# A change to a kernel

A Trainium2 kernel in raw Bass. Each change is traced through the code before it is run; then its result is given, and at the end why.

## The inputs

The reference program's inputs, by name, type and shape:

~~~text
x: float32 [128, 64, 128]
adj: float32 [128, 64, 64]
L0_gnn_W1: float32 [128, 64]
L0_gnn_b1: float32 [128]
L0_gnn_W2: float32 [128, 128]
L0_gnn_b2: float32 [128]
L0_gnn_Wa: float32 [128, 128]
L0_gnn_Wd1: float32 [128, 128]
L0_gnn_bd1: float32 [128]
L0_gnn_Wd2: float32 [128, 128]
L0_gnn_bd2: float32 [128]
L1_gnn_W: float32 [128, 128]
L1_gnn_b_lin: float32 [128]
L1_gnn_att_w1: float32 [128, 256]
L1_gnn_att_b1: float32 [128]
L1_gnn_att_w2: float32 [1, 128]
L1_gnn_att_b2: float32 [1]
L1_gnn_mlp_w1: float32 [128, 256]
L1_gnn_mlp_b1: float32 [128]
L1_gnn_mlp_w2: float32 [128, 128]
L1_gnn_mlp_b2: float32 [128]
L2_gnn_W: float32 [128, 128]
L2_gnn_b: float32 [128]
L3_gnn_W_msg: float32 [256, 128]
L3_gnn_W_upd: float32 [256, 128]
~~~

## The kernel

This version passes the check below.

~~~python
from contextlib import ExitStack
import concourse.bass as bass
import numpy as np
from concourse import mybir
F32 = mybir.dt.float32
I32 = mybir.dt.int32
ALU = mybir.AluOpType
ACT = mybir.ActivationFunctionType
AX = mybir.AxisListType.X
P = 128
GRAPHS, NODES = 128, 64
NG = 64
CUTOFF = 5.0
TILES = GRAPHS // 2
PAIRS = NODES * NODES
BANK = 512
GT = 8
GROUPS = TILES // GT
GB = GT * P // BANK
CHAINS = 8 // (2 * GB)
LN2 = float(np.log(2.0))
OFFSETS = np.linspace(0.0, CUTOFF, NG, dtype=np.float32)
COEFF = float(np.float32(-0.5) / ((OFFSETS[1] - OFFSETS[0]) * (OFFSETS[1] - OFFSETS[0])))
EXP_CAP = 2.0 ** 60
MIN_NORM = 1e-15
MAX_NORM = 1.0 - 0.004
ONE_LESS = 1.0 - 1e-7
SMALL_SQ = 1.0 / 64
LN_EPS = 1e-5
class Chain:
    def __init__(self, nc, sem, name, apart):
        self.nc, self.sem, self.done, self.apart = nc, sem(name), 0, apart
        self.signals = {"load": sem(name + "_load"), "store": sem(name + "_store")}
        self.signalled = {"load": 0, "store": 0}
        self.steps = None
    def step(self, engine, emit):
        if self.steps is not None:
            self.steps.append((engine, emit))
            return
        if self.done:
            engine.wait_ge(self.sem, self.done)
        emit().then_inc(self.sem, 1)
        self.done += 1
    def transfer(self, kind, pairs, wait=True):
        signal, sp = self.signals[kind], self.nc.sync
        self.signalled[kind] += 16 * len(pairs)
        upto = self.signalled[kind]
        def go():
            for dst, src in pairs:
                sp.dma_start(dst, src).then_inc(signal, 16)
            if wait:
                sp.wait_ge(signal, self.total(kind, upto))
                sp.sem_inc(self.apart, 1)
            return sp.nop()
        self.step(sp, go)
    def through(self, kind):
        signal, sp, upto = self.signals[kind], self.nc.sync, self.signalled[kind]
        def go():
            sp.wait_ge(signal, self.total(kind, upto))
            sp.sem_inc(self.apart, 1)
            return sp.nop()
        self.step(sp, go)
    def total(self, kind, upto):
        if self.steps is None:
            return upto
        return self.turn * (self.signalled[kind] - self.before[kind]) + upto
def loop_together(nc, turns, chains, body):
    with nc.Fori(0, turns) as turn:
        for n, c in enumerate(chains):
            c.turn, c.steps, c.before = turn, [], dict(c.signalled)
            body(turn, n)
        per = len(chains[0].steps)
        for k in range(per):
            for c in chains:
                engine, emit = c.steps[k]
                engine.wait_ge(c.sem, turn * per + (c.done + k))
                if engine is nc.sync:
                    engine.sem_inc(c.apart, 1)
                emit().then_inc(c.sem, 1)
    for c in chains:
        c.done += turns * per
        c.steps = None
        for kind in c.signalled:
            c.signalled[kind] = c.before[kind] + turns * (c.signalled[kind] - c.before[kind])
def build(nc, t, out):
    V, A, PE, GP, SP = nc.vector, nc.scalar, nc.tensor, nc.gpsimd, nc.sync
    ctx = ExitStack()
    with ctx:
        def sem(name):
            return ctx.enter_context(nc.semaphore(name))
        def sb(name, shape, dt=F32, where=ctx):
            return where.enter_context(nc.sbuf_tensor(name, shape, dt))
        def dram(name, shape):
            return nc.dram_tensor(name, shape, F32, kind="Internal").ap()
        PS = ctx.enter_context(nc.psum_tensor("PS", [P, 8, BANK], F32))
        def tiles(ap):
            return ap.rearrange("(t p) d -> p t d", p=P)
        x_in = tiles(t["x"].rearrange("b n d -> (b n) d"))
        x_out = tiles(out.rearrange("b n d -> (b n) d"))
        adj_pairs = t["adj"].rearrange("b i j -> b (i j)")
        adj_rows = tiles(t["adj"].rearrange("b i j -> (b i) j"))
        adjT_rows = tiles(t["adjT"].rearrange("b j i -> (b j) i"))
        adj_sq = dram("adj_sq", [GRAPHS, PAIRS])
        x1_d = dram("x1_d", [GRAPHS * NODES, P])
        h_d = dram("h_d", [GRAPHS * NODES, P])
        hw_d = dram("hw_d", [GRAPHS * NODES, P])
        hs_d = dram("hs_d", [GRAPHS * NODES, P])
        att_d = dram("att_d", [GRAPHS * NODES, NODES])
        apart = sem("apart")
        chains = [Chain(nc, sem, f"chain_{n}", apart) for n in range(CHAINS)]
        cur = [chains[0], 0]
        def v(emit): cur[0].step(V, emit)
        def a(emit): cur[0].step(A, emit)
        def pe(emit): cur[0].step(PE, emit)
        def gp(emit): cur[0].step(GP, emit)
        def together(body):
            def one(turn, n):
                cur[0], cur[1] = chains[n], n
                body(turn * CHAINS + n, n)
            loop_together(nc, GROUPS // CHAINS, chains, one)
            cur[0], cur[1] = chains[0], 0
        def load(pairs): cur[0].transfer("load", pairs)
        def store(pairs, wait=False): cur[0].transfer("store", pairs, wait)
        def stored(): cur[0].through("store")
        def const(name, shape):
            return sb(name, shape)
        W = {n: const("w_" + n, [P, P]) for n in
             ("WaT", "W2T", "Wd1T", "Wd2T", "WT", "Wm1LT", "Wm1RT", "Wm2T", "Wg", "Wmsg_s", "Wmsg_r", "Wub", "WsT", "WrT")}
        WrlT = const("WrlT", [P, 2 * P])
        W3 = const("W3", [P, 3 * P])
        W1pad = const("W1pad", [P, 2, P])
        w2sel = const("w2sel", [P, 64])
        cols = {n: const("c_" + n, [P, 1]) for n in
                ("b1", "b1l", "b2", "bd1", "bd1l", "att_b1", "mlp_b1", "att_w2", "att_b2", "off", "hb2")}
        rows = {n: const("r_" + n, [P, P]) for n in ("bd2", "hb", "mlp_b2", "L2_b")}
        ident = const("ident", [P, P])
        ones = const("ones", [P, NODES])
        big = sb("big", [P, TILES * P])
        rfT = big
        x2_all = const("x2_all", [P, TILES])
        cs_all = const("cs_all", [P, TILES])
        smalls = [const(f"small{n}", [P, 30, GT]) for n in range(CHAINS)]
        tmpc = const("tmpc", [P, 8])
        off_i = sb("off_i", [P, 1], I32)
        gp(lambda: GP.memset(ident[:], 0.0))
        gp(lambda: GP.affine_select(out=ident[:], in_=ident[:], compare_op=ALU.not_equal, fill=1.0,
                                    base=0, pattern=[[-1, P]], channel_multiplier=1))
        gp(lambda: GP.memset(ones[:], 1.0))
        gp(lambda: GP.memset(W1pad[:], 0.0))
        gp(lambda: GP.memset(w2sel[:], 0.0))
        gp(lambda: GP.iota(off_i[0:NG, :], [[0, 1]], base=0, channel_multiplier=1))
        gp(lambda: GP.iota(off_i[NG:P, :], [[0, 1]], base=0, channel_multiplier=1))
        def column(ap):
            return ap.rearrange("(p o) -> p o", o=1)
        def across(ap):
            return ap.rearrange("(o n) -> o n", o=1).broadcast_to([P, ap.shape[0]])
        load([
            (W["WaT"][:], t["WaT"]), (W["W2T"][:], t["W2T"]), (W["Wd1T"][:], t["Wd1T"]),
            (W["Wd2T"][:], t["Wd2T"]), (W["WT"][:], t["WT"]), (W["Wm2T"][:], t["Wm2T"]),
            (W["Wm1LT"][:], t["Wm1T"][0:P, :]), (W["Wm1RT"][:], t["Wm1T"][P:2 * P, :]),
            (W["Wg"][:], t["L2_gnn_W"]),
            (W["Wmsg_s"][:], t["L3_gnn_W_msg"][0:P, :]), (W["Wmsg_r"][:], t["L3_gnn_W_msg"][P:2 * P, :]),
            (W["Wub"][:], t["L3_gnn_W_upd"][P:2 * P, :]), (W3[:, P:2 * P], t["L3_gnn_W_upd"][0:P, :]),
            (WrlT[:, 0:P], t["WattT"][P:2 * P, :]), (WrlT[:, P:2 * P], t["WattT"][0:P, :]),
            (W1pad[0:NG, 0, :], t["W1T"]), (W1pad[NG:P, 1, :], t["W1T"]),
            (cols["b1"][:], column(t["L0_gnn_b1"])), (cols["b2"][:], column(t["L0_gnn_b2"])),
            (cols["bd1"][:], column(t["L0_gnn_bd1"])), (cols["att_b1"][:], column(t["L1_gnn_att_b1"])),
            (cols["mlp_b1"][:], column(t["L1_gnn_mlp_b1"])),
            (cols["att_w2"][:], t["L1_gnn_att_w2"].rearrange("o p -> p o")),
            (cols["att_b2"][:], across(t["L1_gnn_att_b2"])),
            (rows["bd2"][:], across(t["L0_gnn_bd2"])), (rows["hb"][:], across(t["L1_gnn_b_lin"])),
            (rows["mlp_b2"][:], across(t["L1_gnn_mlp_b2"])), (rows["L2_b"][:], across(t["L2_gnn_b"])),
        ])
        v(lambda: V.tensor_copy(w2sel[:, 32:33], cols["att_w2"][:]))
        v(lambda: V.tensor_copy(cols["off"][:], off_i[:]))
        v(lambda: V.tensor_scalar(cols["off"][:], cols["off"][:], -CUTOFF, 1.0 / (NG - 1), ALU.mult, ALU.mult))
        v(lambda: V.tensor_scalar(cols["b1l"][:], cols["b1"][:], -LN2, None, ALU.add))
        v(lambda: V.tensor_scalar(cols["bd1l"][:], cols["bd1"][:], -LN2, None, ALU.add))
        v(lambda: V.tensor_scalar(cols["att_b2"][:], cols["att_b2"][:], 0.5, None, ALU.mult))
        pe(lambda: PE.transpose(PS[:, 0, 0:P], W["Wmsg_s"][:], ident[:]))
        pe(lambda: PE.transpose(PS[:, 1, 0:P], W["Wmsg_r"][:], ident[:]))
        v(lambda: V.tensor_copy(W["WsT"][:], PS[:, 0, 0:P]))
        v(lambda: V.tensor_copy(W["WrT"][:], PS[:, 1, 0:P]))
        pe(lambda: PE.matmul(PS[:, 0, 0:P], W["WsT"][:], W["Wub"][:], start=True, stop=True))
        pe(lambda: PE.matmul(PS[:, 1, 0:P], W["WrT"][:], W["Wub"][:], start=True, stop=True))
        v(lambda: V.tensor_copy(W3[:, 0:P], PS[:, 0, 0:P]))
        v(lambda: V.tensor_copy(W3[:, 2 * P:3 * P], PS[:, 1, 0:P]))
        def ts(o, i, s1, op0, s2=None, op1=None):
            if op1 is None:
                v(lambda: V.tensor_scalar(o, i, s1, None, op0))
            else:
                v(lambda: V.tensor_scalar(o, i, s1, s2, op0, op1))
        def tt(o, x, y, op):
            v(lambda: V.tensor_tensor(o, x, y, op))
        def stt(o, x, s, y, op0, op1):
            v(lambda: V.scalar_tensor_tensor(o, x, s, y, op0, op1))
        def recip(o, i):
            v(lambda: V.reciprocal(o, i))
        def act(o, i, f, scale=1.0, bias=0.0):
            a(lambda: A.activation(o, i, f, bias=bias, scale=scale))
        def rsum(o, i):
            v(lambda: V.tensor_reduce(o, i, AX, ALU.add))
        def series(o, q):
            ts(o, q, 1.0 / 11, ALU.mult)
            for d in (9, 7, 5, 3):
                stt(o, o, 1.0 / d, q, ALU.add, ALU.mult)
            ts(o, o, 1.0, ALU.add)
        def artanh_over(o, q, z, ratio, m, w):
            act(w, ratio, ACT.Ln)
            ts(m, z, 0.1, ALU.max)
            recip(m, m)
            stt(w, w, 0.5, m, ALU.mult, ALU.mult)
            series(o, q)
            tt(w, w, o, ALU.subtract)
            ts(m, q, SMALL_SQ, ALU.is_ge)
            tt(w, w, m, ALU.mult)
            tt(o, o, w, ALU.add)
        def artanh(o, z, q, ratio, m, w):
            ts(m, z, -1.0, ALU.mult, 1.0, ALU.add)
            recip(m, m)
            stt(ratio, z, 1.0, m, ALU.add, ALU.mult)
            tt(q, z, z, ALU.mult)
            artanh_over(o, q, z, ratio, m, w)
            tt(o, o, z, ALU.mult)
        with ExitStack() as c0:
            sq = sb("sq0", [P, P], where=c0)
            tt(sq[:], rows["hb"][:], rows["hb"][:], ALU.mult)
            rsum(tmpc[:, 0:1], sq[:])
            act(tmpc[:, 1:2], tmpc[:, 0:1], ACT.Sqrt)
            ts(tmpc[:, 1:2], tmpc[:, 1:2], MIN_NORM, ALU.max)
            recip(tmpc[:, 2:3], tmpc[:, 1:2])
            act(tmpc[:, 3:4], tmpc[:, 1:2], ACT.Tanh)
            ts(tmpc[:, 3:4], tmpc[:, 3:4], MAX_NORM, ALU.min)
            tt(tmpc[:, 3:4], tmpc[:, 3:4], tmpc[:, 2:3], ALU.mult)
            ts(rows["hb"][:], rows["hb"][:], tmpc[:, 3:4], ALU.mult)
            tt(sq[:], rows["hb"][:], rows["hb"][:], ALU.mult)
            rsum(cols["hb2"][:], sq[:])
            ad = sb("ad", [P, PAIRS], where=c0)
            load([(ad[:], adj_pairs)])
            tt(ad[:], ad[:], ad[:], ALU.mult)
            store([(adj_sq, ad[:])], wait=True)
        def bc(col):
            return col.unsqueeze(2).broadcast_to([P, GT, P])
        def brow(row):
            return row[:].unsqueeze(1).broadcast_to([P, GT, P])
        def flat(buf):
            return buf[:].rearrange("p t d -> p (t d)")
        def S(n):
            return smalls[cur[1]][:, n, :]
        def place(n, width=P):
            first = (2 * cur[1] + n) * GB
            return PS[:, first:first + GB * width // P, :].rearrange("p b (t d) -> p (b t) d", d=width)
        def columns(n):
            return place(n).rearrange("p t d -> p (t d)")
        def norm_relu(X, XC, SQ, H, extra=None):
            rsum(S(0), X[:])
            ts(S(0), S(0), 1.0 / P, ALU.mult)
            tt(XC[:], X[:], bc(S(0)), ALU.subtract)
            squares(S(1), XC, SQ)
            ts(S(1), S(1), 1.0 / P, ALU.mult, LN_EPS, ALU.add)
            act(S(1), S(1), ACT.Sqrt)
            recip(S(1), S(1))
            if extra is not None:
                tt(S(1), S(1), extra, ALU.mult)
            stt(H[:], XC[:], 0.0, bc(S(1)), ALU.max, ALU.mult)
        def turn_tiles(SRC, n, DST):
            to = place(n)
            def go():
                for k in range(GT):
                    last = PE.transpose(to[:, k, :], SRC[:, k, :], ident[:])
                return last
            pe(go)
            act(flat(DST), columns(n), ACT.Copy)
        def wide(at, parts):
            to = columns(at)
            def go():
                for c in range(GB):
                    for n, (w, cols_of) in enumerate(parts):
                        last = PE.matmul(to[:, c * BANK:(c + 1) * BANK], w, cols_of(c),
                                         start=n == 0, stop=n == len(parts) - 1)
                return last
            pe(go)
        def half(buf):
            return lambda c: flat(buf)[:, c * BANK:(c + 1) * BANK]
        def per_tile(n, lhs, rhs, width=P):
            region = place(n, width)
            def go():
                for k in range(GT):
                    last = PE.matmul(region[:, k, :], lhs(k), rhs(k), start=True, stop=True)
                return last
            pe(go)
            return region
        def ssp(o, i, bias, bias_l):
            act(o, i, ACT.Exp, bias=bias)
            ts(o, o, EXP_CAP, ALU.min)
            act(o, o, ACT.Ln, scale=0.5, bias=half_col[:])
            stt(o, i, bias_l, o, ALU.add, ALU.max)
        half_col = const("half_col", [P, 1])
        v(lambda: V.memset(half_col[:], 0.5))
        def squares(o, X, SQ):
            act(SQ[:], X[:], ACT.Square)
            rsum(o, SQ[:])
        def gtt(o, x, y, op):
            gp(lambda: GP.tensor_tensor(o, x, y, op))
        def buffers(names, tag, where, width=P):
            return [[sb(f"{n}{tag}{c}", [P, GT, width], where=where) for n in names] for c in range(CHAINS)]
        with ExitStack() as c1:
            bufs = buffers(("X", "XC", "SQ", "H", "HT"), "1", c1)
            def prepare(g, n):
                X, XC, SQ, H, HT = bufs[n]
                load([(X[:], x_in[:, bass.ds(g * GT, GT), :])])
                norm_relu(X, XC, SQ, H)
                turn_tiles(H, 0, HT)
                wide(1, [(W["WaT"][:], half(HT))])
                act(rfT[:, bass.ds(g * (GT * P), GT * P)], columns(1), ACT.Copy)
            for c in chains[1:]:
                c.step(SP, lambda: SP.nop())
            together(prepare)
        nc.all_engine_barrier()
        yT = sb("yT", [P, TILES * P])
        with ExitStack() as c2:
            filter_stage(nc, c2, PS, apart, adj_pairs, adj_sq, rfT, yT, W1pad, W["W2T"], cols, half_col)
        nc.all_engine_barrier()
        U = big[:, 0:TILES * NODES].rearrange("p (t j) -> p t j", j=NODES)
        VT = big[:, TILES * NODES:].rearrange("p (t j) -> p t j", j=NODES)
        VP = sb("VP", [P, TILES, NODES])
        with ExitStack() as c3:
            bufs = buffers(("X", "XC", "SQ", "H", "HT", "MX"), "3", c3)
            pair_bufs = buffers(("y2", "a1", "den", "n1", "q", "z", "m", "w", "T", "oy"), "q", c3, NODES)
            def between(g, n):
                X, XC, SQ, H, HT, MX = bufs[n]
                y2, a1, den, n1, q, z, m, w, T, oy = (x[:] for x in pair_bufs[n])
                nodes = bass.ds(g * GT, GT)
                load([(X[:], x_in[:, nodes, :])])
                to = columns(0)
                pe(lambda: [PE.matmul(to[:, c * BANK:(c + 1) * BANK], W["Wd1T"][:],
                                      yT[:, bass.ds(g * (GT * P) + c * BANK, BANK)],
                                      start=True, stop=True) for c in range(GB)][-1])
                ssp(flat(HT), columns(0), cols["bd1"][:], cols["bd1l"][:])
                y3 = per_tile(1, lambda k: HT[:, k, :], lambda k: W["Wd2T"][:])
                tt(X[:], y3, X[:], ALU.add)
                gtt(X[:], X[:], brow(rows["bd2"]), ALU.add)
                store([(tiles(x1_d)[:, nodes, :], X[:])])
                norm_relu(X, XC, SQ, H)
                turn_tiles(H, 0, HT)
                squares(S(2), H, SQ)
                mx = per_tile(1, lambda k: HT[:, k, :], lambda k: W["WT"][:])
                act(MX[:], mx, ACT.Copy)
                squares(S(3), MX, SQ)
                gtt(SQ[:], MX[:], brow(rows["hb"]), ALU.mult)
                rsum(S(4), SQ[:])
                act(S(5), S(2), ACT.Sqrt)
                act(S(6), S(3), ACT.Sqrt)
                ts(S(5), S(5), MIN_NORM, ALU.max)
                ts(S(6), S(6), MIN_NORM, ALU.max)
                ts(S(7), S(5), ONE_LESS, ALU.min)
                artanh(S(8), S(7), S(9), S(10), S(11), S(12))
                recip(S(13), S(5))
                recip(S(14), S(6))
                tt(S(8), S(8), S(13), ALU.mult)
                tt(S(8), S(8), S(6), ALU.mult)
                act(S(8), S(8), ACT.Tanh)
                ts(S(8), S(8), MAX_NORM, ALU.min)
                tt(S(8), S(8), S(14), ALU.mult)
                tt(S(15), S(8), S(8), ALU.mult)
                tt(S(15), S(15), S(3), ALU.mult)
                tt(S(16), S(8), S(4), ALU.mult)
                ts(S(16), S(16), 2.0, ALU.mult, 1.0, ALU.add)
                stt(S(17), S(15), cols["hb2"][:], S(16), ALU.mult, ALU.add)
                ts(S(17), S(17), MIN_NORM, ALU.max)
                recip(S(17), S(17))
                stt(S(16), S(16), cols["hb2"][:], S(8), ALU.add, ALU.mult)
                tt(S(16), S(16), S(17), ALU.mult)
                ts(S(15), S(15), -1.0, ALU.mult, 1.0, ALU.add)
                tt(S(15), S(15), S(17), ALU.mult)
                tt(H[:], MX[:], bc(S(16)), ALU.mult)
                gtt(SQ[:], brow(rows["hb"]), bc(S(15)), ALU.mult)
                tt(H[:], H[:], SQ[:], ALU.add)
                squares(S(18), H, SQ)
                act(S(19), S(18), ACT.Sqrt)
                ts(S(19), S(19), MIN_NORM, ALU.max)
                recip(S(19), S(19))
                ts(S(19), S(19), MAX_NORM, ALU.mult, 1.0, ALU.min)
                tt(H[:], H[:], bc(S(19)), ALU.mult)
                squares(S(20), H, SQ)
                x2, x2_1 = S(20), S(21)
                v(lambda: V.tensor_copy(x2_all[:, nodes], x2))
                ts(x2_1, x2, -1.0, ALU.mult, 1.0, ALU.add)
                ts(S(22), x2, -2.0, ALU.mult, 1.0, ALU.add)
                tt(S(23), S(22), x2, ALU.add)
                tt(S(23), x2_1, S(23), ALU.subtract)
                tt(S(24), x2, x2, ALU.mult)
                tt(S(24), S(24), S(22), ALU.add)
                recip(S(24), S(24))
                tt(S(23), S(23), S(24), ALU.mult)
                tt(S(24), S(23), S(23), ALU.mult)
                tt(S(24), S(24), x2, ALU.mult)
                series(S(25), S(24))
                tt(S(25), S(25), S(23), ALU.mult)
                tt(S(25), S(25), x2_1, ALU.mult)
                cs = S(25)
                v(lambda: V.tensor_copy(cs_all[:, nodes], cs))
                turn_tiles(H, 0, HT)
                r = per_tile(0, lambda k: HT[:, k, :], lambda k: WrlT[:], 2 * P)
                act(XC[:], r[:, :, 0:P], ACT.Copy)
                tt(SQ[:], r[:, :, P:2 * P], bc(cs), ALU.mult)
                store([(tiles(h_d)[:, nodes, :], H[:]), (tiles(hw_d)[:, nodes, :], XC[:]),
                       (tiles(hs_d)[:, nodes, :], SQ[:])])
                act(MX[:], HT[:], ACT.Square)
                first = 2 * GB * cur[1]
                def dots():
                    for k in range(GT):
                        for b in range(2):
                            ri = slice(b * NODES, (b + 1) * NODES)
                            cj = slice(k * NODES, (k + 1) * NODES)
                            PE.matmul(PS[ri, first, cj], HT[:, k, ri], HT[:, k, ri], start=True, stop=True)
                            last = PE.matmul(PS[ri, first + 1, cj], ones[:], MX[:, k, ri], start=True, stop=True)
                    return last
                pe(dots)
                G = PS[:, first, 0:GT * NODES].rearrange("p (t j) -> p t j", j=NODES)
                Y2 = PS[:, first + 1, 0:GT * NODES].rearrange("p (t j) -> p t j", j=NODES)
                def of_i(col):
                    return col.unsqueeze(2).broadcast_to([P, GT, NODES])
                act(y2, Y2, ACT.Copy)
                ts(a1, G, -2.0, ALU.mult, 1.0, ALU.add)
                gtt(den, y2, of_i(x2), ALU.mult)
                ts(oy, y2, -1.0, ALU.mult, 1.0, ALU.add)
                tt(den, den, a1, ALU.add)
                ts(den, den, MIN_NORM, ALU.max)
                gtt(m, oy, of_i(x2_1), ALU.mult)
                stt(q, G, -2.0, y2, ALU.mult, ALU.add)
                tt(q, q, of_i(x2), ALU.add)
                tt(T, den, m, ALU.mult)
                recip(T, T)
                gtt(n1, a1, y2, ALU.add)
                tt(a1, T, m, ALU.mult)
                stt(q, q, 0.0, a1, ALU.max, ALU.mult)
                act(z, q, ACT.Sqrt)
                tt(m, T, den, ALU.mult)
                gtt(m, m, den, ALU.mult)
                stt(w, z, 1.0, m, ALU.add, ALU.mult)
                stt(w, z, 1.0, w, ALU.add, ALU.mult)
                artanh_over(T, q, z, w, m, w)
                tt(T, T, a1, ALU.mult)
                act(m, oy, ACT.Square)
                tt(VT[:, nodes, :], m, T, ALU.mult)
                gtt(m, T, of_i(x2_1), ALU.mult)
                tt(VP[:, nodes, :], m, of_i(x2_1), ALU.mult)
                stt(U[:, nodes, :], m, -1.0, n1, ALU.mult, ALU.mult)
                stored()
            together(between)
        nc.all_engine_barrier()
        with ExitStack() as c4:
            attend_stage(nc, c4, PS, apart, hw_d, hs_d, att_d, U, VT, w2sel, cols)
        nc.all_engine_barrier()
        with ExitStack() as c5:
            bufs = buffers(("X", "XC", "SQ", "H", "ST", "UU", "AV", "AB", "ABT"), "5", c5)
            pair_bufs = buffers(("at", "am"), "p", c5, NODES)
            for c in range(CHAINS):
                for buf in bufs[c][-3:]:
                    v(lambda buf=buf: V.memset(buf[:], 0.0))
            nc.all_engine_barrier()
            def two_blocks(buf):
                return [(slice(0, NODES), buf[0:NODES, :, 0:NODES]), (slice(NODES, P), buf[NODES:P, :, NODES:P])]
            def finish(g, n):
                X, XC, SQ, H, ST, UU, AV, AB, ABT = bufs[n]
                at, am = pair_bufs[n]
                nodes = bass.ds(g * GT, GT)
                stored()
                load([(X[:], tiles(x1_d)[:, nodes, :]), (H[:], tiles(h_d)[:, nodes, :]),
                      (at[:], tiles(att_d)[:, nodes, :]), (am[:], adj_rows[:, nodes, :])]
                     + [(blk, adj_rows[r, nodes, :]) for r, blk in two_blocks(AB)]
                     + [(blk, adjT_rows[r, nodes, :]) for r, blk in two_blocks(ABT)])
                ts(at[:], at[:], 0.5, ALU.mult, 0.5, ALU.add)
                gtt(am[:], am[:], at[:], ALU.mult)
                tt(at[:], am[:], U[:, nodes, :], ALU.mult)
                rsum(S(0), at[:])
                for r, blk in two_blocks(AV):
                    tt(blk, am[r, :, :], VP[r, nodes, :], ALU.mult)
                small = smalls[cur[1]]
                v(lambda: [V.scalar_tensor_tensor(AV[:, k, :], ident[:], small[:, 0, k:k + 1], AV[:, k, :],
                                                  ALU.mult, ALU.add) for k in range(GT)][-1])
                turn_tiles(AV, 0, XC)
                sup = per_tile(1, lambda k: H[:, k, :], lambda k: XC[:, k, :])
                act(ST[:], sup, ACT.Copy)
                tt(UU[:], H[:], bc(cs_all[:, nodes]), ALU.mult)
                turn_tiles(UU, 0, SQ)
                wide(1, [(W["Wm1LT"][:], half(SQ)), (W["Wm1RT"][:], half(ST))])
                act(flat(ST), columns(1), ACT.Silu, bias=cols["mlp_b1"][:])
                gtt(UU[:], UU[:], brow(rows["mlp_b2"]), ALU.add)
                z2 = per_tile(0, lambda k: ST[:, k, :], lambda k: W["Wm2T"][:])
                tt(UU[:], z2, UU[:], ALU.add)
                squares(S(1), UU, SQ)
                gtt(SQ[:], H[:], UU[:], ALU.mult)
                rsum(S(2), SQ[:])
                x2 = S(3)
                v(lambda: V.tensor_copy(x2, x2_all[:, nodes]))
                ts(S(4), S(3), -1.0, ALU.mult, 1.0, ALU.add)
                act(S(5), S(1), ACT.Sqrt)
                ts(S(5), S(5), MIN_NORM, ALU.max)
                ts(S(6), S(4), MIN_NORM, ALU.max)
                recip(S(6), S(6))
                tt(S(6), S(6), S(5), ALU.mult)
                act(S(6), S(6), ACT.Tanh)
                recip(S(7), S(5))
                tt(S(6), S(6), S(7), ALU.mult)
                tt(S(8), S(6), S(6), ALU.mult)
                tt(S(8), S(8), S(1), ALU.mult)
                tt(S(9), S(6), S(2), ALU.mult)
                ts(S(9), S(9), 2.0, ALU.mult, 1.0, ALU.add)
                tt(S(10), S(8), S(3), ALU.mult)
                tt(S(10), S(10), S(9), ALU.add)
                ts(S(10), S(10), MIN_NORM, ALU.max)
                recip(S(10), S(10))
                tt(S(9), S(9), S(8), ALU.add)
                tt(S(9), S(9), S(10), ALU.mult)
                tt(S(4), S(4), S(6), ALU.mult)
                tt(S(4), S(4), S(10), ALU.mult)
                gtt(UU[:], UU[:], bc(S(4)), ALU.mult)
                tt(H[:], H[:], bc(S(9)), ALU.mult)
                tt(H[:], H[:], UU[:], ALU.add)
                squares(S(11), H, SQ)
                act(S(12), S(11), ACT.Sqrt)
                ts(S(13), S(12), MIN_NORM, ALU.max)
                recip(S(14), S(13))
                ts(S(14), S(14), MAX_NORM, ALU.mult, 1.0, ALU.min)
                tt(S(15), S(13), S(14), ALU.mult)
                ts(S(15), S(15), MIN_NORM, ALU.max)
                ts(S(16), S(15), ONE_LESS, ALU.min)
                artanh(S(17), S(16), S(18), S(19), S(20), S(21))
                recip(S(15), S(15))
                tt(S(17), S(17), S(15), ALU.mult)
                tt(S(17), S(17), S(14), ALU.mult)
                tt(H[:], H[:], bc(S(17)), ALU.mult)
                act(H[:], H[:], ACT.Silu)
                squares(S(22), H, SQ)
                act(S(23), S(22), ACT.Sqrt)
                ts(S(23), S(23), MIN_NORM, ALU.max)
                recip(S(24), S(23))
                act(S(23), S(23), ACT.Tanh)
                ts(S(23), S(23), MAX_NORM, ALU.min)
                tt(S(23), S(23), S(24), ALU.mult)
                tt(H[:], H[:], bc(S(23)), ALU.mult)
                tt(X[:], X[:], H[:], ALU.add)
                rsum(S(25), AB[:])
                ts(S(25), S(25), 1e-8, ALU.add)
                act(S(25), S(25), ACT.Sqrt)
                recip(S(25), S(25))
                norm_relu(X, XC, SQ, H, extra=S(25))
                sup = per_tile(0, lambda k: H[:, k, :], lambda k: ABT[:, k, :])
                act(ST[:], sup, ACT.Copy)
                y = per_tile(1, lambda k: ST[:, k, :], lambda k: W["Wg"][:])
                gtt(X[:], X[:], brow(rows["L2_b"]), ALU.add)
                tt(SQ[:], y, bc(S(25)), ALU.mult)
                tt(X[:], X[:], SQ[:], ALU.add)
                norm_relu(X, XC, SQ, H)
                turn_tiles(H, 0, UU)
                rsum(S(26), ABT[:])
                ts(S(27), S(26), 0.0, ALU.is_gt)
                ts(S(26), S(26), 1.0, ALU.max)
                recip(S(26), S(26))
                tt(S(26), S(26), S(27), ALU.mult)
                y = per_tile(0, lambda k: UU[:, k, :], lambda k: W3[:, 0:2 * P], 2 * P)
                act(XC[:], y[:, :, 0:P], ACT.Copy)
                tt(X[:], y[:, :, P:2 * P], X[:], ALU.add)
                y = per_tile(0, lambda k: UU[:, k, :], lambda k: W3[:, 2 * P:3 * P])
                tt(SQ[:], y, bc(S(27)), ALU.mult)
                gtt(X[:], X[:], SQ[:], ALU.add)
                y = per_tile(1, lambda k: AB[:, k, :], lambda k: XC[:, k, :])
                tt(SQ[:], y, bc(S(26)), ALU.mult)
                tt(X[:], X[:], SQ[:], ALU.add)
                store([(x_out[:, nodes, :], X[:])])
            together(finish)
            for c in chains:
                SP.wait_ge(c.signals["store"], c.signalled["store"])
        nc.all_engine_barrier()
CHUNK = 1024
SLOTS = 8
HALF = PAIRS // 2
N_CHUNKS = TILES * SLOTS
def pipeline(engine, slot, lag):
    for k in range(SLOTS):
        slot(0, k)
    with engine.Fori(1, TILES) as tile:
        for k in range(SLOTS):
            slot(tile, k)
    for k in range(lag):
        slot(TILES, k)
def lagged(tile, k, lag):
    k -= lag
    if k < 0:
        tile, k = tile - 1, k + SLOTS
    if isinstance(tile, int) and not 0 <= tile < TILES:
        return None
    return tile, k
def filter_stage(nc, own, PS, apart, adj_pairs, adj_sq, rfT, yT, W1pad, W2T, cols, half_col):
    V, A, PE, GP, SP = nc.vector, nc.scalar, nc.tensor, nc.gpsimd, nc.sync
    def sem(name):
        return own.enter_context(nc.semaphore(name))
    def sb(name, shape):
        return own.enter_context(nc.sbuf_tensor(name, shape, F32))
    E = [sb(f"f_adj{h}", [P, HALF]) for h in range(2)]
    G = [sb(f"f_gauss{h}", [P, HALF]) for h in range(2)]
    A2 = [[sb(f"f_sq{h}{b}", [P, HALF]) for b in range(2)] for h in range(2)]
    EX = [sb(f"f_ex{n}", [P, CHUNK]) for n in range(2)]
    Hs = [sb(f"f_h{n}", [P, CHUNK]) for n in range(2)]
    GATE = [sb(f"f_gate{n}", [P, CHUNK]) for n in range(2)]
    PR = [sb(f"f_prod{n}", [P, CHUNK]) for n in range(2)]
    HP = [sb(f"f_half{n}", [P, CHUNK // 2]) for n in range(2)]
    PIECE = BANK
    def pre(n):
        return PS[:, 2 * n:2 * n + 2, :].rearrange("p b n -> p (b n)")
    def post(n):
        return PS[:, 4 + 2 * n:6 + 2 * n, :].rearrange("p b n -> p (b n)")
    s_adj = [sem(f"s_adj{h}") for h in range(2)]
    s_sq = [[sem(f"s_sq{h}{b}") for b in range(2)] for h in range(2)]
    s_diff, s_gauss = sem("s_diff"), sem("s_gauss")
    s_pre, s_exp, s_cap, s_ln, s_ssp = sem("s_pre"), sem("s_exp"), sem("s_cap"), sem("s_ln"), sem("s_ssp")
    s_post, s_gate, s_prod, s_half, s_sum = sem("s_post"), sem("s_gate"), sem("s_prod"), sem("s_half"), sem("s_sum")
    def done(engine, s, tile, k, ahead):
        count = tile * SLOTS + (k + ahead)
        if isinstance(count, int) and count <= 0:
            return
        engine.wait_ge(s, count)
    def parts(k):
        return k // 4, (k // 2) % 2, k % 2
    def load_half(tile, h):
        done(SP, s_gauss, tile, 4 * h, -4)
        for b in range(2):
            row = adj_pairs[bass.ds(tile * 2 + b, 1), h * HALF:(h + 1) * HALF]
            SP.dma_start(E[h][b * NG:(b + 1) * NG, :], row.broadcast_to([NG, HALF])).then_inc(s_adj[h], 16)
    def load_squares(tile, h):
        for b in range(2):
            done(SP, s_gate, tile, 4 * h + 2 * b, -6)
            row = adj_sq[bass.ds(tile * 2 + b, 1), h * HALF:(h + 1) * HALF]
            SP.dma_start(A2[h][b][:], row.broadcast_to([P, HALF])).then_inc(s_sq[h][b], 16)
    for h in range(2):
        load_half(0, h)
        load_squares(0, h)
    with SP.Fori(1, TILES) as tile:
        for h in range(2):
            load_half(tile, h)
            load_squares(tile, h)
    def act_slot(tile, k):
        at = lagged(tile, k, 5)
        if at:
            t_, k_ = at
            done(A, s_cap, t_, k_, 1)
            A.activation(EX[k_ % 2][:], EX[k_ % 2][:], ACT.Ln, bias=half_col[:], scale=0.5).then_inc(s_ln, 1)
        at = lagged(tile, k, 4)
        if at:
            t_, k_ = at
            done(A, s_pre, t_, k_, 1)
            done(A, s_ssp, t_, k_, -1)
            A.activation(EX[k_ % 2][:], pre(k_ % 2), ACT.Exp, bias=cols["b1"][:]).then_inc(s_exp, 1)
        at = lagged(tile, k, 0)
        if at:
            h, r = k // 4, k % 4
            piece = slice(r * PIECE, (r + 1) * PIECE)
            if r == 0:
                A.wait_ge(s_adj[h], tile * 32 + 32)
                done(A, s_pre, tile, 4 * h, -4)
            A.activation(E[h][:, piece], E[h][:, piece], ACT.Square, bias=cols["off"][:]).then_inc(s_diff, 1)
            done(A, s_diff, tile, k, 1)
            A.activation(G[h][:, piece], E[h][:, piece], ACT.Exp, scale=COEFF).then_inc(s_gauss, 1)
    A.preload_act_table_set("natural_log_exp_and_others")
    pipeline(A, act_slot, 5)
    def pe_slot(tile, k):
        at = lagged(tile, k, 4)
        if at:
            t_, k_ = at
            h, b, c = parts(k_)
            done(PE, s_gauss, t_, 4 * h, 2 * c + 2)
            done(PE, s_ssp, t_, k_, -1)
            for n in range(2):
                last = PE.matmul(PS[:, 2 * (k_ % 2) + n, :], W1pad[:, b, :],
                                 G[h][:, c * CHUNK + n * BANK:c * CHUNK + (n + 1) * BANK], start=True, stop=True)
            last.then_inc(s_pre, 1)
        at = lagged(tile, k, 6)
        if at:
            t_, k_ = at
            done(PE, s_ssp, t_, k_, 1)
            done(PE, s_prod, t_, k_, -1)
            for n in range(2):
                last = PE.matmul(PS[:, 4 + 2 * (k_ % 2) + n, :], W2T[:],
                                 Hs[k_ % 2][:, n * BANK:(n + 1) * BANK], start=True, stop=True)
            last.then_inc(s_post, 1)
    pipeline(PE, pe_slot, 6)
    def i_major(ap):
        return ap.rearrange("p (i j) -> p i j", j=NODES)
    def gp_slot(tile, k):
        at = lagged(tile, k, 6)
        if at:
            t_, k_ = at
            h, b, c = parts(k_)
            GP.wait_ge(s_sq[h][b], t_ * 16 + 16)
            done(GP, s_prod, t_, k_, -1)
            GP.sem_inc(apart, 1)
            rf = rfT[:, bass.ds(t_ * P + b * NODES, NODES)].unsqueeze(1).broadcast_to([P, CHUNK // NODES, NODES])
            GP.tensor_tensor(i_major(GATE[k_ % 2][:]), rf, i_major(A2[h][b][:, c * CHUNK:(c + 1) * CHUNK]),
                             ALU.mult).then_inc(s_gate, 1)
        at = lagged(tile, k, 7)
        if at:
            t_, k_ = at
            done(GP, s_prod, t_, k_, 1)
            done(GP, s_sum, t_, k_, -1)
            product = i_major(PR[k_ % 2][:])
            GP.tensor_tensor(HP[k_ % 2][:].rearrange("p (i j) -> p i j", j=NODES // 2), product[:, :, 0:NODES // 2],
                             product[:, :, NODES // 2:], ALU.add).then_inc(s_half, 1)
    pipeline(GP, gp_slot, 7)
    def dve_slot(tile, k):
        at = lagged(tile, k, 5)
        if at:
            t_, k_ = at
            done(V, s_exp, t_, k_, 1)
            V.tensor_scalar(EX[k_ % 2][:], EX[k_ % 2][:], EXP_CAP, None, ALU.min).then_inc(s_cap, 1)
        at = lagged(tile, k, 7)
        if at:
            t_, k_ = at
            h, b, c = parts(k_)
            done(V, s_post, t_, k_, 1)
            done(V, s_gate, t_, k_, 1)
            done(V, s_half, t_, k_, -1)
            V.scalar_tensor_tensor(PR[k_ % 2][:], post(k_ % 2), cols["b2"][:], GATE[k_ % 2][:],
                                   ALU.add, ALU.mult).then_inc(s_prod, 1)
        at = lagged(tile, k, 5)
        if at:
            t_, k_ = at
            done(V, s_ln, t_, k_, 1)
            done(V, s_post, t_, k_, -1)
            V.scalar_tensor_tensor(Hs[k_ % 2][:], pre(k_ % 2), cols["b1l"][:], EX[k_ % 2][:],
                                   ALU.add, ALU.max).then_inc(s_ssp, 1)
        at = lagged(tile, k, 8)
        if at:
            t_, k_ = at
            h, b, c = parts(k_)
            done(V, s_half, t_, k_, 1)
            first = b * NODES + h * (NODES // 2) + c * (CHUNK // NODES)
            V.tensor_reduce(yT[:, bass.ds(t_ * P + first, CHUNK // NODES)],
                            HP[k_ % 2][:].rearrange("p (i j) -> p i j", j=NODES // 2), AX, ALU.add).then_inc(s_sum, 1)
    pipeline(V, dve_slot, 8)
DT = 8
DOT_GROUPS = TILES // DT
def attend_stage(nc, own, PS, apart, hw_d, hs_d, att_d, U, VT, w2sel, cols):
    V, A, PE, GP, SP = nc.vector, nc.scalar, nc.tensor, nc.gpsimd, nc.sync
    def sem(name):
        return own.enter_context(nc.semaphore(name))
    def sb(name, shape):
        return own.enter_context(nc.sbuf_tensor(name, shape, F32))
    Q = [sb(f"a_q{b}", [P, PAIRS]) for b in range(2)]
    QV, QU = sb("a_qv", [P, PAIRS]), sb("a_qu", [P, PAIRS])
    ST = [sb(f"a_w{b}", [P, P]) for b in range(2)]
    SI = [sb(f"a_silu{n}", [P, CHUNK]) for n in range(2)]
    W2 = [sb(f"a_w2{b}", [P, 2, 32]) for b in range(2)]
    ATT = sb("a_att", [P, BANK])
    VS, US = sb("a_vs", [P, NODES]), sb("a_us", [P, NODES])
    Z = 7
    att_out = att_d.rearrange("(g m q i) j -> g q m (i j)", g=DOT_GROUPS, q=4, i=BANK // NODES)
    s_w = [sem(f"s_w{b}") for b in range(2)]
    s_ones, s_v, s_u, s_q = sem("s_ones"), sem("s_v"), sem("s_u"), sem("s_q")
    s_vs, s_us = sem("s_vs"), sem("s_us")
    s_sel, s_first, s_silu, s_dot = sem("s_sel"), sem("s_first"), sem("s_silu"), sem("s_dot")
    s_tanh, s_out = sem("s_tanh"), sem("s_out")
    SILU_0, DOT_0, TANH_0, OUT_0, FIRST_0 = 2, 5, 1, 1, 5
    A.nop().then_inc(s_silu, SILU_0)
    PE.nop().then_inc(s_dot, DOT_0)
    PE.nop().then_inc(s_first, FIRST_0)
    A.nop().then_inc(s_tanh, TANH_0)
    SP.nop().then_inc(s_out, OUT_0)
    def rows_of(b):
        return slice(b * NODES, (b + 1) * NODES)
    def before(engine, s, count):
        if not isinstance(count, int) or count > 0:
            engine.wait_ge(s, count)
    def first_and_rest(engine, body):
        body(0)
        with engine.Fori(1, TILES) as tile:
            body(tile)
    def sp_tile(tile):
        for b in range(2):
            before(SP, s_first, (tile - 1) * 8 + (4 * b + 4 + FIRST_0))
            row = bass.ds(tile * P + b * NODES, NODES)
            SP.dma_start(ST[b][rows_of(b), :], hw_d[row, :]).then_inc(s_w[b], 16)
            SP.dma_start(ST[b][rows_of(1 - b), :], hs_d[row, :]).then_inc(s_w[b], 16)
    first_and_rest(SP, sp_tile)
    def by_pair(ap):
        return ap.rearrange("p (i j) -> p i j", j=NODES)
    square = [NODES, NODES, NODES]
    for b in range(2):
        GP.memset(Q[b][rows_of(1 - b), :], 1.0).then_inc(s_ones, 1)
    GP.wait_ge(s_ones, 2)
    for b in range(2):
        o = by_pair(Q[b][rows_of(1 - b), :])
        GP.affine_select(out=o, in_=o, compare_op=ALU.is_equal, fill=0.0, base=0,
                         pattern=[[-1, NODES], [0, NODES]], channel_multiplier=1).then_inc(s_ones, 1)
    def gp_tile(tile):
        for b in range(2):
            r = rows_of(b)
            before(GP, s_v, (tile - 1) * 2 + (b + 1))
            before(GP, s_u, (tile - 1) * 2 + (b + 1))
            GP.sem_inc(apart, 1)
            GP.tensor_copy(VS[r, :], VT[r, bass.ds(tile, 1), :].rearrange("p o i -> p (o i)")).then_inc(s_vs, 1)
            GP.tensor_copy(US[r, :], U[r, bass.ds(tile, 1), :].rearrange("p o j -> p (o j)")).then_inc(s_us, 1)
            before(GP, s_q, (tile - 1) * 2 + (b + 1))
            GP.wait_ge(s_vs, tile * 2 + (b + 1))
            GP.sem_inc(apart, 1)
            GP.affine_select(out=by_pair(QV[r, :]), in_=VS[r, :].unsqueeze(2).broadcast_to(square),
                             compare_op=ALU.is_equal, fill=0.0, base=0,
                             pattern=[[0, NODES], [-1, NODES]], channel_multiplier=1).then_inc(s_v, 1)
            GP.wait_ge(s_us, tile * 2 + (b + 1))
            GP.sem_inc(apart, 1)
            GP.affine_select(out=by_pair(QU[r, :]), in_=US[r, :].unsqueeze(1).broadcast_to(square),
                             compare_op=ALU.is_equal, fill=0.0, base=0,
                             pattern=[[-1, NODES], [0, NODES]], channel_multiplier=1).then_inc(s_u, 1)
    first_and_rest(GP, gp_tile)
    with V.Fori(0, DOT_GROUPS) as g:
        with V.Fori(0, DT) as tl:
            for b in range(2):
                r = rows_of(b)
                graphs = g * (2 * DT) + tl * 2 + (b + 1)
                V.wait_ge(s_v, graphs)
                V.wait_ge(s_u, graphs)
                V.wait_ge(s_first, g * (8 * DT) + tl * 8 + (4 * b + 4 - 8 + FIRST_0))
                V.tensor_tensor(Q[b][r, :], QV[r, :], QU[r, :], ALU.add).then_inc(s_q, 1)
                V.wait_ge(s_dot, g * (8 * DT) + tl * 8 + (4 * b + 4 - 8 + DOT_0))
                V.sem_inc(apart, 1)
                for c in range(2):
                    last = V.tensor_copy(W2[b][:, c, :], w2sel[:, bass.ds(32 - 2 * b - c - tl * 4, 32)])
                last.then_inc(s_sel, 1)
    def pe_slot(g, tl, k):
        n = g * (8 * DT) + (tl * 8 + k)
        if not isinstance(tl, int) or tl < DT:
            b, c = k // 4, k % 4
            if c == 0:
                PE.wait_ge(s_q, g * (2 * DT) + (tl * 2 + (b + 1)))
                PE.wait_ge(s_w[b], g * (32 * DT) + (tl * 32 + 32))
            PE.wait_ge(s_silu, n + (-1 + SILU_0))
            for m in range(2):
                last = PE.matmul(PS[:, 2 * (k % 2) + m, :], ST[b][:],
                                 Q[b][:, c * CHUNK + m * BANK:c * CHUNK + (m + 1) * BANK], start=True, stop=True)
            last.then_inc(s_first, 1)
        if isinstance(tl, int) and tl == 0 and k == 0:
            return
        tl, k = (tl, k - 1) if k else (tl - 1, 7)
        b, c = k // 4, k % 4
        head = isinstance(tl, int) and tl == 0 and k < 2
        if head and k == 0:
            PE.wait_ge(s_tanh, g + TANH_0)
        if c == 0:
            PE.wait_ge(s_sel, g * (2 * DT) + (tl * 2 + (b + 1)))
        PE.wait_ge(s_silu, n + (0 + SILU_0))
        for m in range(2):
            q = (2 * c + m) % 4
            last = PE.matmul(PS[32 * q:32 * q + 32, Z, :], W2[b][:, (2 * c + m) // 4, :],
                             SI[k % 2][:, m * BANK:(m + 1) * BANK], start=head, stop=True, skip_group_check=True)
        last.then_inc(s_dot, 1)
    PE.wait_ge(s_ones, 4)
    with PE.Fori(0, DOT_GROUPS) as g:
        for k in range(8):
            pe_slot(g, 0, k)
        with PE.Fori(1, DT) as tl:
            for k in range(8):
                pe_slot(g, tl, k)
        pe_slot(g, DT, 0)
    with A.Fori(0, DOT_GROUPS) as g:
        with A.Fori(0, DT) as tl:
            for k in range(8):
                n = g * (8 * DT) + tl * 8 + k
                A.wait_ge(s_first, n + (1 + FIRST_0))
                A.wait_ge(s_dot, n + (-1 + DOT_0))
                pre = PS[:, 2 * (k % 2):2 * (k % 2) + 2, :].rearrange("p b n -> p (b n)")
                A.activation(SI[k % 2][:], pre, ACT.Silu, bias=cols["att_b1"][:]).then_inc(s_silu, 1)
        A.wait_ge(s_dot, g * (8 * DT) + (8 * DT + DOT_0))
        A.wait_ge(s_out, g * 64 + OUT_0)
        A.activation(ATT[:], PS[:, Z, :], ACT.Tanh, scale=0.5, bias=cols["att_b2"][:]).then_inc(s_tanh, 1)
        A.wait_ge(s_tanh, g + (1 + TANH_0))
        for q in range(4):
            A.dma_start(att_out[bass.ds(g, 1), q, :, :].rearrange("o m n -> (o m) n"),
                        ATT[32 * q:32 * q + 32, :]).then_inc(s_out, 16)
    SP.wait_ge(s_out, DOT_GROUPS * 64 + OUT_0)
def kernel(**inputs):
    import numpy as _np
    import concourse.bacc as _bacc
    from concourse import mybir as _mybir
    from concourse.bass_utils import run_bass_kernel_spmd as _run
    turned = {"adj": "adjT", "L0_gnn_W1": "W1T", "L0_gnn_W2": "W2T", "L0_gnn_Wa": "WaT", "L0_gnn_Wd1": "Wd1T",
              "L0_gnn_Wd2": "Wd2T", "L1_gnn_W": "WT", "L1_gnn_att_w1": "WattT", "L1_gnn_mlp_w1": "Wm1T",
              "L1_gnn_mlp_w2": "Wm2T"}
    straight = ["x", "adj", "L0_gnn_b1", "L0_gnn_b2", "L0_gnn_bd1", "L0_gnn_bd2", "L1_gnn_b_lin",
                "L1_gnn_att_b1", "L1_gnn_att_w2", "L1_gnn_att_b2", "L1_gnn_mlp_b1", "L1_gnn_mlp_b2",
                "L2_gnn_W", "L2_gnn_b", "L3_gnn_W_msg", "L3_gnn_W_upd"]
    arrays = {n: _np.ascontiguousarray(inputs[n]) for n in straight}
    for n, name in turned.items():
        arrays[name] = _np.ascontiguousarray(_np.swapaxes(_np.asarray(inputs[n]), -1, -2))
    nc = _bacc.Bacc("TRN2", target_bir_lowering=False, num_devices=1)
    t = {n: nc.dram_tensor("in_" + n, a.shape, _mybir.dt.from_np(a.dtype), kind="ExternalInput").ap()
         for n, a in arrays.items()}
    out = nc.dram_tensor("out_x", arrays["x"].shape, _mybir.dt.float32, kind="ExternalOutput").ap()
    build(nc, t, out)
    r = _run(nc, [{"in_" + n: a for n, a in arrays.items()}], core_ids=[0])
    return r.results[0]["out_x"]
~~~

## The check

Each version is built for the chip and then run in the instruction-level simulator with its race detector on. The run must end, and the outputs must be finite and agree with the reference within bounds. A version can fail by a data race, a semaphore race, a deadlock, NaN or inf, wrong values, a read of memory that it has not written, or a refusal by the build. The simulator fills memory that was never written with NaN and refuses most reads of bytes that still belong to an earlier tile.

## Change 1, to the kernel above

~~~diff
--- before.py
+++ after.py
@@ -14,7 +14,7 @@
 TILES = GRAPHS // 2
 PAIRS = NODES * NODES
 BANK = 512
-GT = 8
+GT = 4
 GROUPS = TILES // GT
 GB = GT * P // BANK
 CHAINS = 8 // (2 * GB)
@@ -28,60 +28,76 @@
 SMALL_SQ = 1.0 / 64
 LN_EPS = 1e-5
 class Chain:
-    def __init__(self, nc, sem, name, apart):
-        self.nc, self.sem, self.done, self.apart = nc, sem(name), 0, apart
+    def __init__(self, nc, sem, name, apart, by):
+        self.nc, self.sem, self.done, self.apart, self.by = nc, sem(name), 0, apart, by
         self.signals = {"load": sem(name + "_load"), "store": sem(name + "_store")}
         self.signalled = {"load": 0, "store": 0}
-        self.steps = None
+        self.through_first = []
+        self.steps = self.turn = None
     def step(self, engine, emit):
+        first, self.through_first = self.through_first, []
         if self.steps is not None:
-            self.steps.append((engine, emit))
+            self.steps.append((engine, emit, first))
             return
         if self.done:
-            engine.wait_ge(self.sem, self.done)
-        emit().then_inc(self.sem, 1)
+            engine.wait_ge(self.sem, self.done * self.by)
+        for kind, upto, _ in first:
+            engine.wait_ge(self.signals[kind], upto)
+        emit().then_inc(self.sem, self.by)
         self.done += 1
     def transfer(self, kind, pairs, wait=True):
         signal, sp = self.signals[kind], self.nc.sync
-        self.signalled[kind] += 16 * len(pairs)
-        upto = self.signalled[kind]
         def go():
             for dst, src in pairs:
                 sp.dma_start(dst, src).then_inc(signal, 16)
-            if wait:
-                sp.wait_ge(signal, self.total(kind, upto))
-                sp.sem_inc(self.apart, 1)
             return sp.nop()
         self.step(sp, go)
+        self.signalled[kind] += 16 * len(pairs)
+        if wait:
+            self.through(kind)
     def through(self, kind):
-        signal, sp, upto = self.signals[kind], self.nc.sync, self.signalled[kind]
-        def go():
-            sp.wait_ge(signal, self.total(kind, upto))
-            sp.sem_inc(self.apart, 1)
-            return sp.nop()
-        self.step(sp, go)
-    def total(self, kind, upto):
-        if self.steps is None:
-            return upto
-        return self.turn * (self.signalled[kind] - self.before[kind]) + upto
+        self.through_first.append((kind, self.signalled[kind], self.turn))
+    def write(self, body, turn, n):
+        before = dict(self.signalled)
+        self.turn, self.steps = turn, []
+        body(turn, n)
+        steps, self.steps = self.steps, None
+        self.per_turn = {kind: self.signalled[kind] - before[kind] for kind in before}
+        self.signalled = before
+        return steps
+    def emit_step(self, steps, turn, k):
+        engine, emit, first = steps[k]
+        engine.wait_ge(self.sem, turn * (len(steps) * self.by) + (self.done + k) * self.by)
+        for kind, upto, _ in first:
+            engine.wait_ge(self.signals[kind], turn * self.per_turn[kind] + upto)
+        if engine is self.nc.sync:
+            engine.sem_inc(self.apart, 1)
+        emit().then_inc(self.sem, self.by)
 def loop_together(nc, turns, chains, body):
-    with nc.Fori(0, turns) as turn:
-        for n, c in enumerate(chains):
-            c.turn, c.steps, c.before = turn, [], dict(c.signalled)
-            body(turn, n)
-        per = len(chains[0].steps)
-        for k in range(per):
-            for c in chains:
-                engine, emit = c.steps[k]
-                engine.wait_ge(c.sem, turn * per + (c.done + k))
-                if engine is nc.sync:
-                    engine.sem_inc(c.apart, 1)
-                emit().then_inc(c.sem, 1)
+    ahead, behind = range(len(chains) // 2), range(len(chains) // 2, len(chains))
+    def together(first, second):
+        lists = []
+        for numbers, turn, late in (first, second):
+            for n in numbers:
+                steps = chains[n].write(body, turn, n)
+                mid = len(steps) // 2
+                lists.append((chains[n], steps, turn, range(mid, len(steps)) if late else range(mid)))
+        for k in range(max(len(r) for *_, r in lists)):
+            for c, steps, turn, r in lists:
+                if k < len(r):
+                    c.emit_step(steps, turn, r[k])
+        return len(steps)
+    none = ((), 0, False)
+    together((ahead, 0, False), none)
+    with nc.Fori(0, turns - 1) as turn:
+        together((ahead, turn, True), (behind, turn, False))
+        together((ahead, turn + 1, False), (behind, turn, True))
+    together((ahead, turns - 1, True), (behind, turns - 1, False))
+    per = together((behind, turns - 1, True), none)
     for c in chains:
         c.done += turns * per
-        c.steps = None
         for kind in c.signalled:
-            c.signalled[kind] = c.before[kind] + turns * (c.signalled[kind] - c.before[kind])
+            c.signalled[kind] += turns * c.per_turn[kind]
 def build(nc, t, out):
     V, A, PE, GP, SP = nc.vector, nc.scalar, nc.tensor, nc.gpsimd, nc.sync
     ctx = ExitStack()
@@ -107,7 +123,7 @@
         hs_d = dram("hs_d", [GRAPHS * NODES, P])
         att_d = dram("att_d", [GRAPHS * NODES, NODES])
         apart = sem("apart")
-        chains = [Chain(nc, sem, f"chain_{n}", apart) for n in range(CHAINS)]
+        chains = [Chain(nc, sem, f"chain_{n}", apart, 1 + n // (CHAINS // 2)) for n in range(CHAINS)]
         cur = [chains[0], 0]
         def v(emit): cur[0].step(V, emit)
         def a(emit): cur[0].step(A, emit)
~~~

### Trace

1. The diff in order.
   - `GT` 8→4: then `GROUPS` = 16, `GB` = 1, `CHAINS` = 4; all `[P, GT, …]` buffers, `smalls` and PSUM places change.
   - `Chain`: new `by` and `through_first`; `step` takes pending waits and scales the chain count.
   - `transfer` and `through`: the wait on the load or store semaphore moves from an SP step to whatever step comes next.
   - `write`, `emit_step`: a body is recorded, then steps are emitted with turn-dependent counts.
   - `loop_together`: two chains run half a turn ahead of the other two, with a prologue, `Fori(0, turns - 1)` and an epilogue.
   - `chains`: `by` is 1, 1, 2, 2.

2. Space and banks. A 128-wide buffer shrinks from 4 KiB to 2 KiB per partition while chains go from 2 to 4, so each total stays; `smalls` goes from 2×960 B to 4×480 B. `place(n)` begins at bank `(2*cur[1]+n)*1`, so chain 3 uses banks 6 and 7. At width 256, `place(0, 2P)` takes two banks of two tiles each, which is four tiles. `dots` uses columns up to 4·64 = 256 in banks 2c and 2c+1. No chain touches another's banks. This closes.

3. Do 4 turns of 4 chains cover all tiles? `g = turn*CHAINS+n` runs 0 to 15, and `bass.ds(g*GT, GT)` covers 0 to 63. With `turn+1` in the loop (0..2) plus the prologue at turn 0, the ahead chains start turns 0, 1, 2, 3. Their late halves are emitted for 0, 1, 2 in the loop and 3 in the epilogue. Behind chains: early 0, 1, 2 and late 0, 1, 2 in the loop, then 3 and 3 in the epilogue. All are complete.

4. Chain counts. `engine.wait_ge(self.sem, turn * (len(steps) * self.by) + (self.done + k) * self.by)`. For chain 2 in `prepare`, done = 1 after the SP nop: step 0 waits 2, step 1 waits 4, and turn 1 step 0 waits 2L+2, where each of L steps added 2. These match. `c.done += turns * per` keeps the next stage right.

5. Deferred emission: are slots evaluated late? `S(n)`, `place`, `first` and `small` are evaluated while `cur[1]` is this chain's, and the lambdas hold the results. `g` and `nodes` are local to each body call. No mix-up arises.

6. Load waits outside the loop. After the weight load, `through("load")` leaves one entry, and the following `V.tensor_copy(w2sel…)` step waits for the full total. The load of `ad` is followed by `tt(ad…)`, which waits likewise. The `adj_sq` store with `wait=True` is followed by `V.memset(half_col[:], 0.5)`, which takes its wait. Every DMA has landed before a dependent reader; the Trainium skill's DMA page asks for the full multiple of 16, which these counts are.

7. `prepare`: the load is step 0, and its entry goes to step 1, the `rsum` on V. `write` restores `signalled` to B, and the entry holds B+16. At turn 2 the wait is 2·16 + B+16, after three loads have been issued. Correct. Nothing is left pending at the end of `prepare`, since the last step is the `act` into `rfT`. The next load into `X` waits for the chain's whole previous turn.

8. Which body ends with a pending entry? `between` ends with
   `stt(U[:, nodes, :], m, -1.0, n1, ALU.mult, ALU.mult)` and then `stored()`.
   `stored()` is `through("store")`, now only `self.through_first.append((kind, self.signalled[kind], self.turn))`. No step follows it in that body. `write` neither clears nor emits the list, so the entry survives until the same chain's next `write`, whose first recorded step takes it.

9. The entry's value. Stores per turn in `between` are one DMA for x1 and three for h, hw, hs: 4·16 = 64. At the point of `stored()`, `signalled["store"]` is B+64. B is 16 for chain 0 (`adj_sq`) and 0 for chain 1.

10. Follow chain 0 through the calls.
    - Prologue `write(turn=0)`: step 0 has an empty `first`; the early half is emitted; the entry (store, 80) remains.
    - Loop, first `together`, `write(turn)`: step 0 takes the entry, but only indices from `mid` are emitted, so it is dropped; a new (store, 80) remains.
    - Loop, second `together`, `write(turn+1)`: step 0 takes (store, 80), and this call emits indices from 0.

    Step 0 is the load of `X` on SP. `emit_step` gives `engine.wait_ge(self.signals[kind], turn * self.per_turn[kind] + upto)` with `turn` standing for turn+1. On the first trip that is 1·64 + 80 = 144.

11. Can the store semaphore be 144 there? Chain 0 has increments of 16 from `adj_sq` and 64 from turn 0's four stores, 80 in all. The next 64 come from turn 1's stores, which SP itself issues at later steps of chain 0, behind this wait in SP's program order and also behind its chain count. The third element saved, the recording turn, is ignored as `_`, so nothing subtracts a turn. Does another instruction increment `chain_0_store`? Only `transfer("store")` does. SP therefore waits at 80 for 144 without end. Chain 1 would do the same: 64 present, 128 demanded.

12. Remaining places. Behind chains' first `between` recording has no pending entry, but the static trace records the late half afterwards, and their loop-early step 0 was recorded before any leftover, so it carries no wait there. `finish` begins with `stored()` before its load, giving turn·16 + base, which earlier turns' stores satisfy; it is never reached. `prepare`, the filter stage and their barriers come before `between` and show no unmet count.

13. Weighing. Space, banks, chain counts and load waits hold. The one fault is the trailing `stored()` carried into the next turn with that turn's multiplier, asking for stores not yet issued. It occurs on every schedule at the first trip of the `between` loop. Other engines then wait on the chains and the run should stop with SP blocked on the store semaphore.

Verdict before the run: it deadlocks (chance of passing: 3 in 100).

### Result

The version deadlocked.

~~~text
DeadlockException: Deadlock detected!
simulate(): machine quiescent with 8 timeline(s) still parked — deadlock:
  Core 0: SP waits for an instruction of its own.
  The program has branches, so an instruction said to be still to come may never run.
  Core 0: SP is stuck at I-3054 (EventSemaphore, just before kernel.py:52): chain_0_store (Sem103) is 80 and must be >= 144. SP I-2428 (DMACopy, kernel.py:52) adds 16 on each pass of its loop, and SP is stuck in that loop at I-3054; 8 more instructions would add to it.
  Core 0: PE is stuck at I-9631 (FusedRegOps, just before kernel.py:352): chain_0 (Sem101) is 243 and must be >= 244. PL I-2545 (TensorTensor, kernel.py:320) adds 1 on each pass of its loop, and PL is stuck in that loop at I-3235; 512 more instructions would add to it.
  Core 0: PL is stuck at I-3235 (TensorTensor, kernel.py:320): chain_0 (Sem101) is 243 and must be >= 251. ACT I-1883 (Activation, kernel.py:216) adds 1 on each pass of its loop, and ACT is stuck in that loop at I-3137; 512 more instructions would add to it.
  Core 0: ACT is stuck at I-3137 (Activation, kernel.py:216): chain_0 (Sem101) is 243 and must be >= 245. PL I-2545 (TensorTensor, kernel.py:320) adds 1 on each pass of its loop, and PL is stuck in that loop at I-3235; 512 more instructions would add to it.
  Core 0: DVE is stuck at I-3155 (TensorScalarPtr, kernel.py:206): chain_0 (Sem101) is 243 and must be >= 246. PL I-2545 (TensorTensor, kernel
~~~

## Trying a fix

Steps 8 to 11 found it: SP stands at `chain_0_store` 80 of 144, and `chain_0` 243 is turn 1's load of `between`. A repair must emit the trailing wait within its own turn; correcting only the multiplier leaves the last stores unwaited before `attend_stage`.

~~~diff
--- before.py
+++ after.py
@@ -62,4 +62,6 @@
         self.turn, self.steps = turn, []
         body(turn, n)
+        if self.through_first:
+            self.step(self.nc.sync, self.nc.sync.nop)
         steps, self.steps = self.steps, None
         self.per_turn = {kind: self.signalled[kind] - before[kind] for kind in before}
~~~

`between` gains a last SP step that takes the pending entry: chain 0 waits for turn·64 + 80, which that turn's stores reach, so no entry crosses turns. The barrier then follows waited stores of `hw_d` and `hs_d`. Every chain gains one step, so `per` and `mid` stay common. `finish` and `attend_stage` have not yet run at `GT` 4 and could still hide a fault, though their banks and counts look sound. Chance of passing: 85 in 100.

The patched version passed the check.

The run confirms that the build and simulation end with agreeing outputs, though not on a chip. The patch cures the fault: the wait has a step in the turn that recorded it. It gives up part of the deferral, since SP holds later transfers of all chains until those stores land. Waiting at the head of `between` could mend it too, with the last turn's stores awaited before the barrier, so "must emit the trailing wait within its own turn" above is too strict.

## Why change 1 failed

A semaphore wait is never met when the increments that it still needs stand behind it on the same engine. The rule comes from the code and the message. A chip would hang too (not run).

Before the change, `through` was an SP step of its own in the same body. Its count used that body's turn, and SP passed it before the barrier, so no entry could outlive the turn.

The trace in hindsight. The forecast was right, by the real cause. Steps 8 to 11 decided it.

Step 13 is false in "The one fault is the trailing `stored()` carried into the next turn with that turn's multiplier". The same dangling entry also leaves the behind chains' step 0 in the loop without any store wait, a fact that step 12 states. It also leaves the last stores unwaited before `attend_stage` loads `hw_d` and `hs_d`. The unwaited last stores are a possible race, not run; the patched version does not have it, since each turn ends with its own wait. Step 12 also omits the epilogue, where chain 2's step 0 would ask for 3·64 + 64 = 256 with 192 present, not run.

To carry over. When a wait that was its own step becomes a note attached to the next step, look for bodies that end with it. Then compute its count with the turn of the step that finally carries it.
